# A change to a kernel

A Trainium2 kernel in Tile. Each change is traced through the code before it is run; then its result is given, and at the end why.

## The kernel

This version passes the check below. Parts that the changes do not touch are left out, as marked.

~~~python
from contextlib import ExitStack
import numpy as np
import concourse.bass as bass
import concourse.tile as tile
from concourse import mybir
from concourse._compat import with_exitstack
F32 = mybir.dt.float32
BF16 = mybir.dt.bfloat16
I32 = mybir.dt.int32
AF = mybir.ActivationFunctionType
ALU = mybir.AluOpType
AX = mybir.AxisListType
PSUM = bass.MemoryType.PSUM
DRAM = bass.MemoryType.DRAM
P = 128
NB = 4
T = 1024
NT = 8
D = 128
def _constants():
    i = np.arange(P)
    row, col = i[:, None], i[None, :]
    parts = []
    def rows(a):
        a = np.asarray(a, np.float32)
        return np.ascontiguousarray(np.broadcast_to(a.reshape(1, -1), (P, a.size)))
    parts.append(("ident", np.eye(P)))
    parts.append(("tri", row <= col))
    parts.append(("neg_ssd", np.where(col >= row, 0.0, -1e30)))
    parts.append(("tril", col < row))
# ... lines 31 to 39 stand in the diff
    ang = (np.arange(T, dtype=np.float32)[:, None] * inv_freq[None, :]).astype(np.float32)
    tile_major = lambda a: a.reshape(NT, P, 4).transpose(1, 0, 2).reshape(P, NT * 4)
    parts.append(("cos", tile_major(np.cos(ang))))
    parts.append(("sin", tile_major(np.sin(ang))))
    parts.append(("kinv", rows(1.0 / np.arange(1, 17))))
    parts.append(("kidx", rows(np.arange(1, 17))))
    parts.append(("before", rows(np.tril(np.ones((8, 8)), -1))))
    parts.append(("freqs", rows(np.float32(1.0) / np.power(np.float32(10000.0), np.arange(16, dtype=np.float32) / np.float32(16.0)))))
    pick = np.zeros((P, 8, P))
    for e in range(8):
        pick[e, e, :] = 1.0
    parts.append(("pick", pick.reshape(P, -1)))
    at, where = 0, {}
    for name, a in parts:
        where[name] = (at, a.shape[1])
        at += a.shape[1]
    return np.concatenate([np.asarray(a, np.float32) for _, a in parts], axis=1), where
CONST, CONST_AT = _constants()
def weave(*parts):
    at = [[0.0, n, gen, 1.0 / steps] for n, (gen, steps) in enumerate(parts)]
    while at:
        first = min(at)
        if next(first[2], at) is at:
            at.remove(first)
        first[0] += first[3]
def drain(gen):
    for _ in gen:
        pass
class Kit:
    def __init__(self, tc, const_sb):
# ... lines 70 to 72 left out
        self.ident = self.c("ident")
    def c(self, name):
        at, n = CONST_AT[name]
        return self.const_sb[:, at : at + n]
    def copy(self, out, in_):
        self.n_copy += 1
        if self.n_copy % 2:
            self.nc.vector.tensor_copy(out, in_)
        else:
            self.nc.scalar.copy(out, in_)
    def transpose_tiles(self, ps, tag, sources, dst, evac=None):
        for at in range(0, len(sources), 4):
            group = sources[at : at + 4]
            pt = ps.tile([P, 4, P], F32, tag=tag, name="pt")
            for n, src in enumerate(group):
                self.nc.tensor.transpose(pt[:, n, :], src, self.ident)
            (evac or self.copy)(
                dst[:, at * P : (at + len(group)) * P],
                pt[:, : len(group), :].rearrange("p n c -> p (n c)"),
            )
    def layernorm(self, pool, x, out, eps, n_tiles=NT):
        nc = self.nc
        st = pool.tile([P, n_tiles, 6], F32, tag="ln_st", name="ln_st")
        mv = pool.tile([P, n_tiles, 2], F32, tag="ln_mv", name="ln_mv")
        rs = pool.tile([P, n_tiles], F32, tag="ln_rs", name="ln_rs")
        for t in range(n_tiles):
            nc.vector.bn_stats(st[:, t, :], x[:, t, :])
            nc.vector.bn_aggr(mv[:, t, :], st[:, t, :])
        nc.scalar.activation(rs, mv[:, :, 1], AF.Sqrt, bias=eps)
        nc.vector.reciprocal(rs, rs)
        off = pool.tile([P, n_tiles], F32, tag="ln_off", name="ln_off")
        nc.vector.scalar_tensor_tensor(off, mv[:, :, 0], -1.0, rs, op0=ALU.mult, op1=ALU.mult)
        for t in range(n_tiles):
            nc.scalar.activation(out[:, t, :], x[:, t, :], AF.Identity, bias=off[:, t : t + 1], scale=rs[:, t : t + 1])
# ... lines 107 to 111 left out
        nc.scalar.activation(e, e, AF.Exp, scale=-1.0)
        nc.scalar.activation(e, e, AF.Ln, bias=1.0)
        nc.vector.scalar_tensor_tensor(out, x, 0.0, e, op0=ALU.max, op1=ALU.add)
    def fp4(self, pool, x, out, n_blocks, rows=P, tag=""):
# ... lines 116 to 118 left out
        wide = lambda a: a.unsqueeze(2).to_broadcast([rows, n_blocks, 16])
        amax, scale, rs = small("amax"), small("scale"), small("rs")
# ... lines 121 to 127 left out
        sign = b
# ... lines 129 to 138 left out
        half = amax
# ... lines 140 to 142 left out
    def top2(self, pool, score, n_tiles, tag):
# ... lines 144 to 148 left out
        before = self.c("before").rearrange("p (e j) -> p e j", j=8)
# ... lines 150 to 153 left out
        flat = lambda a: a.rearrange("p t e j -> p t (e j)")
        wide = self.c("before").unsqueeze(1).to_broadcast([P, n_tiles, 64])
# ... lines 156 to 158 left out
        two = pool.tile([P, n_tiles, 8], F32, tag=tag + "_two", name="two")
        nc.vector.tensor_scalar(two, rank, 2.0, None, op0=ALU.is_lt)
        return two
    def update(self, x, s, g):
        self.nc.gpsimd.tensor_tensor(s, s, g, ALU.mult)
        self.nc.gpsimd.tensor_tensor(x, x, s, ALU.add)
# ... lines 165 to 170 left out
    nc, W = k.nc, {}
# ... lines 172 to 188 left out
        W[name] = w.tile([P, 4], F32, tag=name, name=name)
        bcast_row(nc, nc.sync, W[name], I[src])
    for name, src in (("fg", "L0_ffn_w_gate"), ("fu", "L0_ffn_w_up")):
        W[name] = raw.tile([P, 3, D], F32, tag=name, name=name)
# ... lines 193 to 197 left out
def prepare0(k, w, W, ps):
# ... lines 199 to 201 left out
    k.transpose_tiles(ps, "tr", [W["win"]], W["winT"])
    W["zdtT"] = w.tile([P, 260], F32, tag="zdtT", name="zdtT")
    W["xbcT"] = w.tile([P, 512], F32, tag="xbcT", name="xbcT")
    k.transpose_tiles(ps, "tr", [W["wzx"][:, c, :] for c in (0, 1)], W["zdtT"], one_scale)
    k.transpose_tiles(ps, "tr", [W["wzx"][:, c, :] for c in (2, 3, 4, 5)], W["xbcT"], one_scale)
    pt = ps.tile([P, 512], F32, tag="tr", name="pt")
# ... lines 208 to 217 left out
    with k.tc.tile_pool(name="q0", bufs=1) as qp:
        for name in ("fg", "fu"):
            W[name + "T"] = w.tile([P, 352], F32, tag=name + "T", name=name + "T")
# ... lines 221 to 224 left out
            drain(k.fp4(qp, third, third, 8, rows=96, tag="s"))
            pt = ps.tile([P, 512], F32, tag="tr", name="pt")
# ... lines 227 to 233 left out
        pt = ps.tile([P, 512], F32, tag="tr", name="pt")
# ... lines 235 to 238 left out
HT = NT // 2
def layer0(k, W, x_all, eps5, ps):
    nc, tc = k.nc, k.tc
    with tc.tile_pool(name="l0c", bufs=1) as keep, tc.tile_pool(name="l0", bufs=2) as p1, tc.tile_pool(name="l0d", bufs=2) as p2:
# ... lines 243 to 246 left out
        units = [(half, b) for half in range(2) for b in range(NB)]
# ... lines 248 to 250 left out
            xn = p2.tile([P, HT, D], F32, tag="xn", name="xn")
# ... lines 252 to 258 left out
        now = start(*units[0])
        drain(upto(now[3]))
# ... lines 261 to 270 left out
    xnT = p1.tile([P, HT * P], F32, tag="xnT", name="xnT")
    k.transpose_tiles(ps, "tr", [xn[:, t, :] for t in range(HT)], xnT)
# ... lines 273 to 280 left out
    wide = lambda name: k.c(name)[:, 16 * half : 16 * half + 16].rearrange("p (t f) -> p t f", f=4).unsqueeze(2).to_broadcast([P, 4, 16, 4])
# ... lines 282 to 294 left out
    nc.scalar.activation(ss, ss, AF.Sqrt, bias=eps5, scale=1.0 / D)
# ... lines 296 to 300 left out
    k.transpose_tiles(ps, "tr", [hq[:, t, :] for t in range(HT)], hT)
# ... lines 302 to 318 left out
        xp = p2.tile([P, 3 + HT * P], F32, tag="xp", name="xp")
# ... lines 320 to 337 left out
        pt = ps.tile([P, 4, P], F32, tag="tr", name="pt")
# ... lines 339 to 357 left out
    wide = lambda a: a.unsqueeze(2).to_broadcast([P, 16, 64])
# ... lines 359 to 361 left out
        heads = xs[:, t, :].rearrange("p (h d) -> p h d", d=64)
# ... lines 363 to 367 left out
        at = slice(c * P, (c + 1) * P)
        pr = ps.tile([P, 4, P], F32, tag="mm", name="pr")
# ... lines 370 to 380 left out
        py = ps.tile([P, 512], F32, tag="mm", name="py")
# ... lines 382 to 417 left out
    nc.scalar.activation(ss2, ss2, AF.Sqrt, bias=eps5, scale=1.0 / 256)
# ... lines 419 to 421 left out
        k.transpose_tiles(ps, "tr", [sz[:, t, 0:P], sz[:, t, P:256]], yT.rearrange("p c n -> p (c n)"))
        po = ps.tile([P, 512], F32, tag="o", name="po")
# ... lines 424 to 435 left out
        k.transpose_tiles(ps, "tr", [xq[:, 0, :], xq[:, 1, :]], xqT)
# ... lines 437 to 447 left out
        yield from k.fp4(p2, blocks(hm), blocks(hm), 44, tag="h")
        yield
        po = ps.tile([P, 4, D], F32, tag="o", name="po")
        for t in range(2):
            pt = ps.tile([P, 4, P], F32, tag="tr", name="pt")
# ... lines 453 to 464 left out
    nc, W = k.nc, {}
# ... lines 466 to 468 left out
    W["bias"] = w.tile([P, 3, 16, 8], F32, tag="bias1", name="bias1")
# ... lines 470 to 495 left out
def layer1(k, W, x_all, eps5, ps):
    nc, tc = k.nc, k.tc
    with tc.tile_pool(name="l1", bufs=1) as p1, tc.tile_pool(name="l1d", bufs=2) as p2:
# ... lines 499 to 501 left out
        units = [(half, b) for half in range(2) for b in range(NB)]
# ... lines 503 to 505 left out
            xn = p2.tile([P, HT, D], F32, tag="xn", name="xn")
            k.layernorm(p2, x, xn, eps5, HT)
            xnT = p2.tile([P, HT * P], F32, tag="xnT", name="xnT")
            k.transpose_tiles(ps, "tr", [xn[:, t, :] for t in range(HT)], xnT)
# ... lines 510 to 514 left out
                k.transpose_tiles(ps, "tr", [masked], maskedT)
# ... lines 516 to 520 left out
        now = start(*units[0])
        drain(upto(now[3]))
# ... lines 523 to 558 left out
def heads1(k, W, p1, p2, ps, xnT, maskedT, s, keep):
    nc = k.nc
    R = 4 * 16
# ... lines 562 to 570 left out
        heads = lambda n: qkv[:, t, n, :].rearrange("p (h d) -> p h d", d=8)
# ... lines 572 to 578 left out
    rows = lambda a: a.rearrange("p (r n) -> p r n", n=16)
    wide = lambda a: a.unsqueeze(2).to_broadcast([P, R, 16])
    srt = yield from sort16(k, p2, scf, R)
    new = lambda name: p2.tile([P, R * 16], F32, tag=name, name=name)
# ... lines 583 to 623 left out
def moe1(k, W, p1, p2, ps, xnT, g):
# ... lines 625 to 630 left out
    two = k.top2(p2, logit, HT, "m1")
# ... lines 632 to 641 left out
    for e in range(8):
# ... lines 643 to 652 left out
        po = ps.tile([P, 4, D], F32, tag="o", name="po")
# ... lines 654 to 663 left out
def load2(k, w, raw, I):
    nc, W = k.nc, {}
    a = lambda name: I["L2_attn_" + name]
    f = lambda name: I["L2_ffn_" + name]
    def new(name, shape, src, dtype=F32):
        W[name] = w.tile(shape, dtype, tag=name, name=name)
        nc.sync.dma_start(out=W[name], in_=src)
# ... lines 671 to 676 left out
    new("qw", [P, 2, 256], a("Q_w").rearrange("(c p) n -> p c n", p=P))
    new("outw", [P, 2, D], a("out_w").rearrange("(c p) n -> p c n", p=P))
    new("cw", [P, 2, 4], a("conv_w").rearrange("(c p) k -> p c k", p=P))
    W["ro"] = w.tile([P, 256], F32, tag="ro", name="ro")
    for b in range(NB):
# ... lines 682 to 685 left out
        W[name] = w.tile([P, n], F32, tag=name, name=name)
        col_load(nc, nc.sync, W[name], a(src))
    for name, src, n in (("vb", a("in_proj_b")[768:800], 32), ("gb", a("gate_b"), 112), ("ldt", a("log_dt_scale"), 16)):
        W[name] = w.tile([P, n], F32, tag=name, name=name)
# ... lines 690 to 699 left out
def prepare2(k, w, W, ps):
    nc = k.nc
    W["upT"] = w.tile([P, 8 * 176], BF16, tag="upT", name="upT")
# ... lines 703 to 705 left out
    W["gateT"] = w.tile([P, 8], F32, tag="gateT", name="gateT")
    up, dn, sup = W["up"], W["dn"], W["sup"]
    k.transpose_tiles(ps, "tr", [up[:, c, :] for c in range(11)], W["upT"])
    for e in range(9):
        pt = ps.tile([P, 2, P], F32, tag="tr", name="pt")
        nc.tensor.transpose(pt[:, 0, :], dn[:, e, 0:128], k.ident)
        nc.tensor.transpose(pt[0:48, 1, :], dn[:, e, 128:176], k.ident)
        dst = W["dnT"][:, e] if e < 8 else W["sdnT"]
        k.copy(dst[:, 0, :], pt[:, 0, :])
        k.copy(dst[0:48, 1, :], pt[0:48, 1, :])
    pt = ps.tile([P, 184], F32, tag="tr", name="pt")
    nc.tensor.transpose(pt[:, 0:128], sup[:, 0, :], k.ident)
    nc.tensor.transpose(pt[:, 128:176], sup[0:48, 1, :], k.ident[0:48, 0:48])
    nc.tensor.transpose(pt[:, 176:184], W["gate8"], k.ident[0:8, 0:8])
    k.copy(W["supT"], pt[:, 0:176])
    k.copy(W["gateT"], pt[:, 176:184])
    W["outd"] = w.tile([P, 2, D], F32, tag="outd", name="outd")
# ... lines 723 to 729 stand in the diff
        wide = lambda name: dram.tile([P, NB * NT, D], F32, tag=name, name=name)
        xd, rd, gd = wide("xd"), wide("rd"), wide("gd")
        szd = dram.tile([P, 2, NB * T], F32, tag="szd", name="szd")
        kd = dram.tile([256, NB * T], F32, tag="kd", name="kd")
        qd = dram.tile([256, NB * T], F32, tag="qd", name="qd")
        small = lambda name, shape=(P, 512): keep.tile(list(shape), F32, tag=name, name=name)
        cosp, sinp, outg = small("cosp"), small("sinp"), small("outg")
        coef = {name: small(name) for name in ("bias0", "bias1", "scale", "decay")}
        o = small("o", (P, T))
        late = ExitStack()
        with tc.tile_pool(name="l2g", bufs=1, side="right") as gp:
            raw = {
                "V": gp.tile([P, 32, 32], F32, tag="V", name="V"),
                "G": gp.tile([P, 7, 32, 16], F32, tag="G", name="G"),
                "N": gp.tile([P, 2, 32, 16], F32, tag="N", name="N"),
            }
            with tc.tile_pool(name="l2p", bufs=1) as p1, tc.tile_pool(name="l2pd", bufs=2) as p2:
                xn = p1.tile([P, NB * NT, D], F32, tag="xn", name="xn")
                for b in range(NB):
                    k.layernorm(p2, x_all[:, tokens(b), :], xn[:, tokens(b), :], eps5)
                    nc.sync.dma_start(out=xd[:, tokens(b), :], in_=xn[:, tokens(b), :])
                project2(k, W, p1, p2, ps, xn, rd, szd, kd, qd, raw)
            f1 = late.enter_context(tc.tile_pool(name="l2f", bufs=1))
            f2 = late.enter_context(tc.tile_pool(name="l2fd", bufs=2))
            experts = experts2(k, W, f1, f2, ps, xd, gd)
            with tc.tile_pool(name="l2m", bufs=1) as mp:
                gates2(k, W, mp, ps, raw, cosp, sinp, outg, coef, experts)
        with late, tc.tile_pool(name="l2s1", bufs=1) as p1, tc.tile_pool(name="l2s", bufs=2) as p2, \
                tc.tile_pool(name="l2sd", bufs=2, space=DRAM) as dram2:
            scan2(k, p1, p2, ps, dram2, kd, qd, coef, o, experts)
        with tc.tile_pool(name="l2o", bufs=2) as p2:
            retT = p2.tile([P, T], F32, tag="retT", name="retT")
            retrieve2(k, p2, ps, o, cosp, sinp, outg, retT)
            for b in range(NB):
                sz = p2.tile([P, 2, T], F32, tag="szb", name="szb")
                nc.sync.dma_start(out=sz, in_=szd[:, :, b * T : (b + 1) * T])
                g = p2.tile([P, NT, D], F32, tag="g", name="g")
                nc.sync.dma_start(out=g, in_=gd[:, tokens(b), :])
                resid = p2.tile([P, NT, D], F32, tag="resid", name="resid")
# ... lines 769 to 774 stand in the diff
        if b < NB:
            xn = p1.tile([P, NT, D], F32, tag="xn", name="xn")
            nc.scalar.dma_start(out=xn, in_=xd[:, b * NT : (b + 1) * NT, :])
            return xn
    xn = load(0)
    for b in range(NB):
        xnT = p1.tile([P, T], F32, tag="xnT", name="xnT")
        k.transpose_tiles(ps, "tr", [xn[:, t, :] for t in range(NT)], xnT)
        xn = load(b + 1)
        yield
        g = p1.tile([P, NT, D], F32, tag="g", name="g")
        yield from moe2(k, W, p1, p2, ps, xnT, g)
        nc.scalar.dma_start(out=gd[:, b * NT : (b + 1) * NT, :], in_=g)
def moe2(k, W, p1, p2, ps, xnT, g):
    nc = k.nc
    pl = ps.tile([P, 64], F32, tag="o", name="pl")
    for t in range(NT):
        nc.tensor.matmul(pl[:, 8 * t : 8 * t + 8], xnT[:, t * P : (t + 1) * P], W["gateT"], start=True, stop=True)
# ... lines 793 to 795 left out
    nc.vector.tensor_tensor(biased, score, W["ebias"].unsqueeze(1).to_broadcast([P, NT, 8]), ALU.add)
    two = k.top2(p1, biased, NT, "m2")
    nc.vector.tensor_tensor(score, score, two, ALU.mult)
    yield
    for half in range(2):
        tok = slice(half * 512, (half + 1) * 512)
        pt = ps.tile([P, 4, P], F32, tag="tr", name="pt")
        for t in range(4):
            nc.tensor.transpose(pt[0:8, t, :], score[:, 4 * half + t, :], k.ident)
        sT = p2.tile([8, 512], F32, tag="sT", name="sT")
        k.copy(sT, pt[0:8].rearrange("p n c -> p (n c)"))
        yield
        h = p1.tile([P, 8, 2, 512], BF16, tag="h", name="h")
        def weighted(e):
# ... lines 810 to 812 left out
            nc.vector.tensor_tensor(xin, xnT[:, tok], pb, ALU.mult)
            return xin
        ahead = weighted(0)
        for e in range(8):
            yield
            xin, ahead = ahead, weighted(e + 1) if e < 7 else None
            for c, n in ((0, 128), (1, 48)):
                ph = ps.tile([P, 512], F32, tag="mm", name="ph")
                first = e * 176 + c * 128
                nc.tensor.matmul(ph[0:n], W["upT"][:, first : first + n], xin, start=True, stop=True)
# ... lines 823 to 832 left out
        po = ps.tile([P, 4, D], F32, tag="o", name="po")
# ... lines 834 to 842 left out
def project2(k, W, p1, p2, ps, xn, rd, szd, kd, qd, raw):
# ... lines 844 to 852 left out
    for b in range(NB):
        xg = p1.tile([P, 2, 3 + T], F32, tag="xg", name="xg")
        nc.vector.memset(xg[:, :, 0:3], 0.0)
        for half in range(2):
            tok = slice(b * T + half * 512, b * T + half * 512 + 512)
# ... lines 858 to 862 left out
            k.transpose_tiles(ps, "tr", [xr[:, n, :] for n in range(4)], xrT, weigh)
# ... lines 864 to 868 left out
            kk = p2.tile([P, 2, 512], F32, tag="kk", name="kk")
# ... lines 870 to 872 left out
            for c in range(2):
                at = 3 + half * 512
# ... lines 875 to 895 left out
            for n, t in enumerate(tiles):
                part = slice(n * P, (n + 1) * P)
                at = n * 8 + half * 4 + b
                pv = ps.tile([P, 304], F32, tag="o", name="pv")
# ... lines 900 to 919 left out
    new = lambda name: mp.tile([P, 512], F32, tag=name, name=name)
    G = [raw["G"][:, n].rearrange("p t h -> p (t h)") for n in range(7)]
    heads = lambda a: a.rearrange("p (t h) -> p t h", h=16)
# ... lines 923 to 943 left out
    nc.scalar.activation(det, ah, AF.Square, bias=1.0)
# ... lines 945 to 972 left out
    k.transpose_tiles(ps, "tr", block(c), pc)
    next(beside, None)
    k.transpose_tiles(ps, "tr", block(s), psn)
# ... lines 976 to 1001 left out
    k.transpose_tiles(ps, "tr", block(qc), cosp)
    next(beside, None)
    k.transpose_tiles(ps, "tr", block(qs), sinp)
# ... lines 1005 to 1032 left out
        k.transpose_tiles(ps, "tr", block(src), coef[name])
CH = 8
# ... lines 1035 to 1042 left out
    new = lambda name, shape: p1.tile(shape, F32, tag=name, name=name)
# ... lines 1044 to 1051 left out
    gp.tensor_tensor(pre, pre, coef["scale"], ALU.mult)
# ... lines 1053 to 1055 left out
        first = v if n == 0 else gp
# ... lines 1057 to 1070 left out
        gp.tensor_tensor(F, F, coef["scale"][:, cols].unsqueeze(1).to_broadcast([P, CH - 1, P]), ALU.mult)
# ... lines 1072 to 1105 left out
def scan2(k, p1, p2, ps, dram, kd, qd, coef, o, beside):
    nc = k.nc
    v = nc.vector
    whole = p1.tile([P, 512 // CH], F32, tag="whole", name="whole")
# ... lines 1110 to 1124 left out
    st = ps.tile([P, 512], F32, tag="st", name="st")
    S = st[:, 256:273]
    v.memset(S[:, 0:16], 0.0)
    v.memset(S[:, 16:17], 1.0)
    last = None
    def states(i, w):
        nonlocal last
        at = slice(i * P, (i + 1) * P)
        kt, qt = p2.tile([P, 16, P], F32, tag="kt", name="kt"), p1.tile([P, 16, P], F32, tag="qt", name="qt")
        for dst, src in ((kt, kd), (qt, qd)):
# ... lines 1135 to 1150 left out
            more = p2.tile([P, 16], F32, tag="first", name="first")
# ... lines 1152 to 1154 left out
        flat = lambda a: a.rearrange("p d t -> p (d t)")
        v.tensor_tensor_scan(flat(hist), flat(mz), flat(hist), 0.0, ALU.mult, ALU.add)
        last = p2.tile([P, 16], F32, tag="last", name="last")
# ... lines 1158 to 1161 left out
    before = None
    for i in range(NT):
# ... lines 1164 to 1166 left out
        for c in range(NC):
            if c % (NC // 2) == 0:
                part = slice(c * CH, c * CH + P // 2)
                ktc, kdc = p2.tile([P, 17, P // 2], F32, tag="ktc", name="ktc"), p2.tile([P, 16, P // 2], F32, tag="kdc", name="kdc")
                for s in range(2):
                    row = slice(64 * s, 64 * s + 64)
# ... lines 1173 to 1192 left out
        before = states(i, w)
        next(before)
    for _ in range(3):
        next(before, None)
    for _ in beside:
        pass
def retrieve2(k, p2, ps, o, cosp, sinp, outg, retT):
    nc = k.nc
    O = p2.tile([P, 8, 2, 64], F32, tag="O", name="O")
    k.transpose_tiles(ps, "tr", [o[:, (n % 2 * 4 + n // 2) * P :][:, 0:P] for n in range(NT)], O.rearrange("p a s c -> p (a s c)"))
    wide = lambda a: a.rearrange("p (a c) -> p a c", c=64)
# ... lines 1204 to 1212 left out
    tiles = [ret[:, 2 * tt4 + half].rearrange("p c s -> p (c s)") for half in range(2) for tt4 in range(4)]
    k.transpose_tiles(ps, "tr", tiles, retT)
def out2(k, W, p2, ps, b, retT, sz, resid, eps5):
    nc = k.nc
    y = p2.tile([P, 2, T], F32, tag="y", name="y")
    st = p2.tile([P, 2, 2, 6], F32, tag="st", name="st")
    mv = p2.tile([P, 2, 2], F32, tag="mv", name="mv")
    rows = slice(32 * b, 32 * b + 32)
    for c in range(2):
        for half in range(2):
            tok = slice(half * 512, (half + 1) * 512)
# ... lines 1224 to 1230 left out
    flat = p2.tile([P, 4], F32, tag="flat", name="flat")
# ... lines 1232 to 1238 left out
    scale = p2.tile([P, 2], F32, tag="scale", name="scale")
    shift = p2.tile([P, 2], F32, tag="shift", name="shift")
    nc.scalar.activation(scale, pm[:, 2:4], AF.Sqrt, bias=eps5)
    nc.vector.reciprocal(scale, scale)
    nc.vector.tensor_tensor(scale, scale, W["gnw"], ALU.mult)
    nc.vector.tensor_tensor(shift, scale, pm[:, 0:2], ALU.mult)
    nc.vector.tensor_tensor(shift, W["gnb"], shift, ALU.subtract)
    for c in range(2):
        nc.vector.tensor_scalar(y[:, c, :], y[:, c, :], scale[:, c : c + 1], shift[:, c : c + 1], op0=ALU.mult, op1=ALU.add)
        nc.gpsimd.tensor_tensor(y[:, c, :], y[:, c, :], sz[:, c, :], ALU.mult)
    for half in range(2):
        po = ps.tile([P, 4, D], F32, tag="o", name="po")
        for t in range(4):
            at = (4 * half + t) * P
            for c in range(2):
                nc.tensor.matmul(po[:, t, :], y[:, c, at : at + P], W["outw"][:, c, :], start=(c == 0), stop=(c == 1))
        r = resid[:, 4 * half : 4 * half + 4, :]
        nc.vector.tensor_tensor(r, r, po, ALU.add)
INV3 = 1.0 / 8 ** 0.5
def load3(k, w, I):
    nc, W = k.nc, {}
    for name in ("Wq", "Wk", "Wv", "Wp"):
# ... lines 1261 to 1264 left out
    W["rel"] = w.tile([P, 2, D], F32, tag="rel", name="rel")
    nc.sync.dma_start(out=W["rel"], in_=I["L3_attn_rel_embed"].rearrange("(c p) d -> p c d", p=P))
# ... lines 1267 to 1273 left out
    return a.rearrange("p (i j r) -> p i j r", j=4, r=32)[:, :, :, 0:8]
def heads_of(a):
    return a.rearrange("p (i j d) -> p i j d", j=4, d=8)
def prepare3(k, w, W, ps):
    nc = k.nc
    new = lambda name, shape: w.tile(shape, F32, tag=name, name=name)
    for name in ("Wq", "Wk"):
        W[name + "T"] = new(name + "T", [P, 512])
        nc.vector.memset(W[name + "T"], 0.0)
        pt = ps.tile([P, P], F32, tag="tr", name="pt")
# ... lines 1284 to 1292 stand in the diff
    with k.tc.tile_pool(name="pad3", bufs=1) as rp:
        pad = rp.tile([P, 2, 512], F32, tag="pad", name="pad")
        nc.vector.memset(pad, 0.0)
        for c in range(2):
            for i in range(4):
                nc.gpsimd.tensor_copy(spread(pad[:, c, :])[:, i], heads_of(W["rel"][:, c, :])[:, i])
        for i in range(4):
            k.transpose_tiles(ps, "tr", [pad[:, c, i * P : (i + 1) * P] for c in (0, 1)], W["emb"][:, i, :])
        e0 = rp.tile([P, 4], F32, tag="e0", name="e0")
        nc.vector.tensor_copy(e0, W["emb"][:, :, 0])
        for i in range(4):
            nc.vector.tensor_scalar(W["emb"][:, i, :], W["emb"][:, i, :], e0[:, i : i + 1], None, op0=ALU.subtract)
        nc.vector.tensor_scalar(W["emb"][:, :, 0], e0, -1.0, None, op0=ALU.mult)
        for name in ("gate", "up", "down"):
            f = rp.tile([P, 3, D], F32, tag="f" + name, name="f" + name)
# ... lines 1308 to 1438 stand in the diff
    low = [p2.tile([P, 3], F32, tag=f"low{j}", name="low") for j in range(4)]
    least = [3e38] * 4
    plain = max(0, t - 4) * P
    for first in range(0, n, 512):
        last = min(first + 512, n)
# ... lines 1444 to 1450 stand in the diff
            if first < plain:
                nc.vector.tensor_scalar(
                    neg[:, 0:plain], sc[:, j, 0:plain], -INV3, None, op0=ALU.mult, op1=ALU.min, accum_out=m[:, 0:1]
                )
                least[j] = m[:, 0:1]
            begin = max(first, plain)
            slot = 4 - t + begin // P
# ... lines 1458 to 1497 stand in the diff
            tag: stack.enter_context(tc.tile_pool(name=f"{name}_{tag}", bufs=n, space=PSUM)) for tag, n in bufs.items()
        }
    def tile(self, shape, dtype, tag, name):
        return self.pools[tag].tile(shape, dtype, tag=tag, name=name)
@with_exitstack
def tile_kernel(ctx: ExitStack, tc: tile.TileContext, I, out):
    nc = tc.nc
    const = ctx.enter_context(tc.tile_pool(name="const", bufs=1))
    n_const = CONST_AT["pick"][0]
    const_sb = const.tile([P, n_const], F32, tag="const_sb", name="const_sb")
    nc.sync.dma_start(out=const_sb, in_=I["const"][:, 0:n_const])
# ... lines 1509 to 1515 stand in the diff
        ps = PsumTags(st, tc, {"mm": 4, "tr": 2, "o": 2}, "ps0")
        with tc.tile_pool(name="raw0", bufs=1) as raw0:
            W = load0(k, w0, raw0, I)
            src = I["L0_attn_x"].rearrange("b (t p) d -> p b t d", p=P)
            for b in range(NB):
                nc.sync.dma_start(out=x_all[:, b * NT : (b + 1) * NT, :], in_=src[:, b])
            W1 = load1(k, w1, I)
            prepare0(k, w0, W, ps)
        layer0(k, W, x_all, eps5, ps)
    with tc.tile_pool(name="w2", bufs=1) as w2:
        with tc.tile_pool(name="raw2", bufs=1) as raw2:
            W2 = load2(k, w2, raw2, I)
            with ExitStack() as st:
                ps = PsumTags(st, tc, {"mm": 4, "tr": 2, "o": 2}, "ps1")
                prepare1(k, w1, W1, ps)
                layer1(k, W1, x_all, eps5, ps)
            right.close()
            st2 = ExitStack()
# ... lines 1534 to 1547 stand in the diff
    nc = bacc.Bacc("TRN2", target_bir_lowering=False, num_devices=1)
    arrays, I = {}, {}
    for name, a in list(inputs.items()) + [("const", CONST)]:
        a = np.ascontiguousarray(a)
        arrays[f"in_{name}"] = a
        I[name] = nc.dram_tensor(f"in_{name}", a.shape, mybir.dt.from_np(a.dtype), kind="ExternalInput").ap()
    out = nc.dram_tensor("out_0", (NB, T, D), F32, kind="ExternalOutput").ap()
    with tile.TileContext(nc) as tc:
        tile_kernel(tc, I, out)
    r = run_bass_kernel_spmd(nc, [arrays], core_ids=[0])
    return r.results[0]["out_0"]
~~~

## The check

Each version is built for the chip and then run in the instruction-level simulator with its race detector on. The run must end, and the outputs must be finite and agree with the reference within bounds. A version can fail by a data race, a semaphore race, a deadlock, NaN or inf, wrong values, a read of memory that it has not written, or a refusal by the build. The simulator fills memory that was never written with NaN and refuses most reads of bytes that still belong to an earlier tile. Tile gives a tile its slot at its first write; tiles of one tag take their slots in the order in which the code first writes them, while other ready work may be reordered; a deadlock over slots is found when the kernel is built.

## Change 1, to the kernel above

~~~diff
--- before.py
+++ after.py
@@ -31,9 +31,9 @@
     parts.append(("bd8", np.kron(np.eye(16), np.ones((8, 8)))))
     parts.append(("bd16", np.kron(np.eye(8), np.full((16, 16), 1.0 / 16.0))))
     parts.append(("ones", np.ones((P, P))))
-    parts.append(("neg_causal", np.where(col > row, -1e9 * np.sqrt(8.0), 0.0)))
-    parts.append(("upper", col > row))
-    parts.append(("offdiag", col != row))
+    parts.append(("sel3", (row // 32 == col // 8 % 4) & (row // 8 % 4 == col // 32)))
+    parts.append(("of_a", (row // 8 % 4) == np.arange(4)[None, :]))
+    parts.append(("of_t", (row % 8) == np.arange(8)[None, :]))
     parts.append(("sel16", (row // 16) == np.arange(8)[None, :]))
     parts.append(("rep8", np.where(row < 8, (col % 8) == row, 0.0)))
     inv_freq = (np.float32(1.0) / np.power(np.float32(10000.0), np.arange(0, 8, 2, dtype=np.float32) / np.float32(8.0))).astype(np.float32)
@@ -723,7 +723,7 @@
     for c in range(2):
         nc.vector.tensor_scalar(W["outd"][:, c, :], W["outw"][:, c, :], W["dpar"][:, c : c + 1], None, op0=ALU.mult)
     nc.scalar.activation(W["ldt"], W["ldt"], AF.Exp)
-def layer2(k, W, x_all, eps5, ps):
+def layer2(k, W, x_all, eps5, ps, x3):
     nc, tc = k.nc, k.tc
     tokens = lambda b: slice(b * NT, (b + 1) * NT)
     with tc.tile_pool(name="l2", bufs=1) as keep, tc.tile_pool(name="l2dram", bufs=1, space=DRAM) as dram:
@@ -769,6 +769,7 @@
                 nc.sync.dma_start(out=resid, in_=rd[:, tokens(b), :])
                 out2(k, W, p2, ps, b, retT, sz, resid, eps5)
                 k.update(x_all[:, tokens(b), :], resid, g)
+                nc.sync.dma_start(out=x3[:, tokens(b), :], in_=x_all[:, tokens(b), :])
 def experts2(k, W, p1, p2, ps, xd, gd):
     nc = k.nc
     def load(b):
@@ -1284,9 +1285,18 @@
         nc.tensor.transpose(pt, W[name], k.ident)
         for i in range(4):
             k.copy(spread(W[name + "T"])[:, i], heads_of(pt)[:, i])
-    for name in ("Wv", "Wp"):
-        W[name + "T"] = new(name + "T", [P, D])
-        k.transpose_tiles(ps, "tr", [W[name]], W[name + "T"])
+    W["WvT"] = new("WvT", [P, D])
+    k.transpose_tiles(ps, "tr", [W["Wv"]], W["WvT"])
+    W["WpB"] = new("WpB", [P, 4, 4, D])
+    with k.tc.tile_pool(name="wide3", bufs=1) as rp:
+        wide = rp.tile([P, 4, 4, 4, 8], F32, tag="wide", name="wide")
+        for a in range(4):
+            nc.gpsimd.tensor_copy(wide[:, :, :, a, :], W["Wp"].rearrange("p (i j d) -> p i j d", j=4, d=8))
+        for i in range(4):
+            pt = ps.tile([P, P], F32, tag="tr", name="pt")
+            nc.tensor.transpose(pt, wide[:, i].rearrange("p j a d -> p (j a d)"), k.ident)
+            for a in range(4):
+                nc.vector.tensor_scalar(W["WpB"][:, i, a, :], pt, k.c("of_a")[:, a : a + 1], None, op0=ALU.mult)
     W["bpw"] = new("bpw", [P, D])
     nc.gpsimd.tensor_copy(W["bpw"], W["bp"])
     W["emb"] = new("emb", [P, 4, 256])
@@ -1308,131 +1318,162 @@
             nc.vector.tensor_scalar(f, W[name], 1.0 / 127.0, None, op0=ALU.mult)
             W[name + "T"] = new(name + "T", [P, 3, D])
             k.transpose_tiles(ps, "tr", [f[:, c, :] for c in range(3)], W[name + "T"].rearrange("p c d -> p (c d)"))
-VW = 9
-def layer3(k, W, x_all, out, eps5, ps):
+def layer3(k, W, x3, out, eps5, ps):
     nc, tc = k.nc, k.tc
-    dst = out.rearrange("b (t p) d -> p b t d", p=P)
     with ExitStack() as st:
         pool = lambda name, bufs, **kw: st.enter_context(tc.tile_pool(name=name, bufs=bufs, **kw))
-        p1, p2, dram = pool("l3", 1), pool("l3d", 2), pool("rel3", 2, space=DRAM)
-        deep = {"S": pool("l3s", 8), "prob": pool("l3p", 4)}
-        v9 = p1.tile([P, NT, 16 * VW + 23], F32, tag="v9", name="v9")
-        nc.vector.memset(v9, 0.0)
-        nc.vector.memset(v9[:, :, 0 : 16 * VW].rearrange("p t (h d) -> p t h d", d=VW)[:, :, :, 8:9], 1.0)
-        for b in range(NB):
-            x = x_all[:, b * NT : (b + 1) * NT, :]
-            xn = p1.tile([P, NT, D], F32, tag="xn", name="xn")
-            k.layernorm(p2, x, xn, eps5)
-            xnT = p1.tile([P, T], F32, tag="xnT", name="xnT")
-            k.transpose_tiles(ps, "tr", [xn[:, t, :] for t in range(NT)], xnT)
-            g = p1.tile([P, NT, D], F32, tag="g", name="g")
-            ffn3(k, W, p1, ps, xnT, g)
-            s = p1.tile([P, NT, D], F32, tag="s", name="s")
-            attention3(k, W, p1, p2, deep, ps, dram, xnT, v9, s)
-            k.update(x, s, g)
-            nc.sync.dma_start(out=dst[:, b], in_=x)
-def ffn3(k, W, p1, ps, xnT, g):
-    nc = k.nc
-    h = p1.tile([P, 4, T], F32, tag="k", name="h")
-    for c in range(3):
-        pgu = ps.tile([P, 2, 2, 512], F32, tag="sc", name="pgu")
-        for n, name in enumerate(("gateT", "upT")):
-            for half in range(2):
-                tok = slice(half * 512, (half + 1) * 512)
-                nc.tensor.matmul(pgu[:, n, half, :], W[name][:, c, :], xnT[:, tok], start=True, stop=True)
-        flat = lambda n: pgu[:, n].rearrange("p a c -> p (a c)")
-        nc.scalar.activation(h[:, c, :], flat(0), AF.Silu)
-        nc.vector.tensor_tensor(h[:, c, :], h[:, c, :], flat(1), ALU.mult)
+        p1, p2, dram = pool("l3", 1), pool("l3d", 2), pool("rel3", 3, space=DRAM)
+        deep = {"rel": pool("l3r", 3), "S": pool("l3s", 5), "T": pool("l3t", 5)}
+        vb = [p1.tile([P, 32, 4, 4, 8], F32, tag=f"vb{n}", name="vb") for n in range(2)]
+        for v in vb:
+            nc.gpsimd.memset(v, 0.0)
+        units = [(b, i, t) for b in range(NB) for i in range(4) for t in range(NT)]
+        batch, group, flats, rels = {}, {}, {}, {}
+        def begin(b):
+            batch[b] = begin3(k, W, p2, deep, ps, dram, x3, b, eps5)
+        def project(n):
+            if n < 4 * NB:
+                b, i = divmod(n, 4)
+                group[n] = project3(k, W, p2, deep, ps, batch[b], vb[n % 2], i)
+        def ahead(n):
+            if n < len(units):
+                b, i, t = units[n]
+                if t % 2 == 0:
+                    flats[n // 2] = relative3(k, W, p1, ps, dram, group[4 * b + i]["q"], i, t // 2)
+                rels[n] = shear3(k, deep, flats[n // 2], t)
+        def scores(n):
+            if n < len(units):
+                b, i, t = units[n]
+                return scores3(k, p2, deep, ps, group[4 * b + i], rels[n], t)
+        begin(0)
+        project(0)
+        for n in range(3):
+            ahead(n)
+        now = scores(0)
+        weights = o = None
+        for n, (b, i, t) in enumerate(units):
+            at = 4 * b + i
+            S, now = now, scores(n + 1)
+            if t % 2 == 0:
+                weights = [deep["T"].tile([P, 2, T], F32, tag="T", name="wT") for _ in range(4)]
+            for j in range(4):
+                nc.vector.transpose(weights[j][:, t % 2, 0 : (t + 1) * P], S[j][:, 0 : (t + 1) * P])
+            if t == 0:
+                o = ps.tile([P, 8, 32], F32, tag="o", name="po")
+            if t % 2:
+                weigh3(k, weights, vb[at % 2], o, t // 2)
+            if t == 2 and i == 1 and b + 1 < NB:
+                begin(b + 1)
+            if t == 3:
+                project(at + 1)
+            if t == NT - 1:
+                if i == 0:
+                    batch[b]["on"] = p1.tile([P, 4, 256], F32, tag="on", name="on")
+                finish3(k, p2, ps, o, group[at]["sums"], batch[b]["on"][:, i, :])
+                if i == 3:
+                    end3(k, W, deep, ps, batch[b], out[b])
+            ahead(n + 3)
+def begin3(k, W, p2, deep, ps, dram, x3, b, eps5):
+    nc = k.nc
+    x = p2.tile([P, 2, 4, D], F32, tag="x", name="x")
     for half in range(2):
-        po = ps.tile([P, 4, D], F32, tag="tr", name="po")
         for t in range(4):
-            at = (4 * half + t) * P
-            for c in range(3):
-                nc.tensor.matmul(po[:, t, :], h[:, c, at : at + P], W["downT"][:, c, :], start=(c == 0), stop=(c == 2))
-        nc.scalar.activation(g[:, 4 * half : 4 * half + 4, :], po, AF.Silu)
-def attention3(k, W, p1, p2, deep, ps, dram, xnT, v9, s):
-    nc = k.nc
-    q = p1.tile([P, 4, 1 + T], F32, tag="q", name="q")
-    nc.vector.memset(q[:, :, 0:1], 0.0)
-    kk = p1.tile([P, 4, T], F32, tag="k", name="k")
-    for dst, name in ((q[:, :, 1:], "WqT"), (kk, "WkT")):
-        for ii in range(2):
-            pp = ps.tile([P, 2, T], F32, tag="sc", name="pp")
-            for i in range(2):
-                for half in range(2):
-                    tok = slice(half * 512, (half + 1) * 512)
-                    n = 2 * ii + i
-                    nc.tensor.matmul(pp[:, i, tok], W[name][:, n * P : (n + 1) * P], xnT[:, tok], start=True, stop=True)
-            nc.vector.tensor_copy(dst[:, 2 * ii, :], pp[:, 0, :])
-            nc.scalar.copy(dst[:, 2 * ii + 1, :], pp[:, 1, :])
+            at = b * NT + 4 * half + t
+            nc.sync.dma_start(out=x[32 * t : 32 * t + 32, half], in_=x3[:, at, :].rearrange("(a i) d -> i a d", i=32))
+    wide = lambda name: deep["T"].tile([P, 2, T], F32, tag="T", name=name)
+    xn = wide("xn")[:, 0, :].rearrange("p (n d) -> p n d", d=D)
+    k.layernorm(p2, x.rearrange("p h a d -> p (h a) d"), xn, eps5)
+    xnT = p2.tile([P, T], F32, tag="xnT", name="xnT")
+    for half in range(2):
+        pt = ps.tile([P, 4, P], F32, tag="tr", name="pt")
+        for a in range(4):
+            nc.tensor.transpose(pt[:, a, :], xn[:, 4 * half + a, :], k.ident)
+        dst = xnT[:, half * 512 : (half + 1) * 512].rearrange("p (t a i) -> p a t i", t=4, a=4)
+        k.copy(dst, pt.rearrange("p a (t i) -> p a t i", i=32))
     pv = ps.tile([P, 2 * NT, D], F32, tag="sc", name="pv")
     for t in range(NT):
         nc.tensor.matmul(pv[:, t, :], xnT[:, t * P : (t + 1) * P], W["WvT"], start=True, stop=True)
-    nc.vector.tensor_copy(
-        v9[:, :, 0 : 16 * VW].rearrange("p t (h d) -> p t h d", d=VW)[:, :, :, 0:8],
-        pv[:, 0:NT].rearrange("p t (h d) -> p t h d", d=8),
-    )
-    o = p1.tile([P, NT, D], F32, tag="oo", name="oo")
-    units = [(i, t) for i in range(4) for t in range(NT)]
-    rels = {}
-    def ahead(n):
-        if n < len(units) and n % 2 == 0:
-            rels[n // 2] = relative3(k, W, p2, ps, dram, q, units[n][0], units[n][1] // 2)
-    ahead(0)
-    ahead(2)
-    S = scores3(k, p2, deep, ps, q, kk, rels[0], *units[0])
-    po = None
-    for n, (i, t) in enumerate(units):
-        if n + 1 < len(units):
-            now = scores3(k, p2, deep, ps, q, kk, rels[(n + 1) // 2], *units[n + 1])
-        if t % 4 == 0:
-            po = ps.tile([P, 4, P], F32, tag="o", name="po")
-        weigh3(k, deep, ps, v9, S, po, i, t)
-        if t % 4 == 3:
-            finish3(k, p2, ps, po, o, i, t // 4)
-        ahead(n + 3)
-        S = now
-    oT = p1.tile([P, T], F32, tag="oT", name="oT")
-    k.transpose_tiles(ps, "tr", [o[:, t, :] for t in range(NT)], oT)
-    pp = ps.tile([P, 2 * NT, D], F32, tag="sc", name="pp")
-    for t in range(NT):
-        nc.tensor.matmul(pp[:, t, :], oT[:, t * P : (t + 1) * P], W["WpT"], start=True, stop=True)
-    nc.vector.tensor_tensor(s, pp[:, 0:NT], W["bpw"].unsqueeze(1).to_broadcast([P, NT, D]), ALU.add)
-def relative3(k, W, p2, ps, dram, q, i, pair):
-    nc = k.nc
-    r = p2.tile([P, 4, 2, 256], F32, tag="r", name="r")
+    v = wide("v")[:, 0, :].rearrange("p (n d) -> p n d", d=D)
+    nc.scalar.copy(v, pv[:, 0:NT])
+    vd = dram.tile([T, D], F32, tag="vd", name="vd")
+    nc.sync.dma_start(out=vd.rearrange("(t p) d -> p t d", p=P), in_=v)
+    g = p2.tile([P, 2, 4, D], F32, tag="g", name="g")
+    for half in range(2):
+        ffn3(k, W, wide("h").rearrange("p a c -> p (a c)")[:, 0:1536], ps, xnT, g, half)
+    return {"x": x, "xnT": xnT, "vd": vd, "g": g}
+def ffn3(k, W, h, ps, xnT, g, half):
+    nc = k.nc
+    h = h.rearrange("p (c t) -> p c t", c=3)
+    tok = xnT[:, half * 512 : (half + 1) * 512].rearrange("p (t a i) -> p a t i", t=4, a=4)
+    for c in range(3):
+        pgu = ps.tile([P, 4, 512], F32, tag="sc", name="pgu")
+        for n, name in enumerate(("gateT", "upT")):
+            nc.tensor.matmul(pgu[:, n, :].rearrange("p (a t i) -> p a t i", a=4, t=4), W[name][:, c, :], tok, start=True, stop=True)
+        nc.scalar.activation(h[:, c, :], pgu[:, 0, :], AF.Silu)
+        nc.vector.tensor_tensor(h[:, c, :], h[:, c, :], pgu[:, 1, :], ALU.mult)
+    po = ps.tile([P, 4, D], F32, tag="tr", name="po")
+    for a in range(4):
+        for c in range(3):
+            nc.tensor.matmul(po[:, a, :], h[:, c, a * P : (a + 1) * P], W["downT"][:, c, :], start=(c == 0), stop=(c == 2))
+    nc.scalar.activation(g[:, half], po, AF.Silu)
+def project3(k, W, p2, deep, ps, seq, vb, i):
+    nc = k.nc
+    q = p2.tile([P, 1 + T], F32, tag="q", name="q")
+    kk = p2.tile([P, T], F32, tag="k", name="k")
+    nc.gpsimd.memset(q[:, 0:1], 0.0)
+    pp = ps.tile([P, 2, T], F32, tag="sc", name="pp")
+    for n, name in enumerate(("WqT", "WkT")):
+        for half in range(2):
+            tok = slice(half * 512, (half + 1) * 512)
+            nc.tensor.matmul(pp[:, n, tok], W[name][:, i * P : (i + 1) * P], seq["xnT"][:, tok], start=True, stop=True)
+    nc.scalar.copy(q[:, 1:], pp[:, 0, :])
+    nc.scalar.copy(kk, pp[:, 1, :])
+    v = deep["T"].tile([P, 2, T], F32, tag="T", name="vr")[:, 0, :].rearrange("p (n c) -> p n c", c=32)
+    for a in range(4):
+        rows = slice(32 * a, 32 * a + 32)
+        nc.sync.dma_start(out=v[rows], in_=seq["vd"].rearrange("(n r) d -> r n d", r=32)[:, :, 32 * i : 32 * i + 32])
+        nc.gpsimd.tensor_copy(vb[rows, :, :, a, :], v[rows].rearrange("p n (j d) -> p n j d", d=8))
+    return {"q": q, "k": kk, "sums": p2.tile([P, 4, NT], F32, tag="sums", name="sums")}
+def relative3(k, W, p1, ps, dram, q, i, pair):
+    nc = k.nc
+    r = p1.tile([P, 4, 2, 256], F32, tag="r", name="r")
     for jp in range(2):
         js = (2 * jp, 2 * jp + 1)
         pr = [ps.tile([P, 2, 256], F32, tag="tr", name="pr") for _ in js]
         for m in range(2):
             for j, to in zip(js, pr):
                 at, t = slice(32 * j, 32 * j + 8), 2 * pair + m
-                nc.tensor.matmul(to[:, m, :], q[at, i, t * P : (t + 1) * P], W["emb"][at, i, :], start=True, stop=True)
+                nc.tensor.matmul(to[:, m, :], q[at, t * P : (t + 1) * P], W["emb"][at, i, :], start=True, stop=True)
         for j, to in zip(js, pr):
             nc.scalar.copy(r[:, j], to)
-    flat = dram.tile([8, P, 384], F32, tag="flat", name="flat")
-    rows, r8 = flat.rearrange("n p u -> p n u"), r.rearrange("p j m u -> p (j m) u")
-    nc.sync.dma_start(out=rows[:, :, 0:256], in_=r8)
-    nc.sync.dma_start(out=rows[:, :, 256:384], in_=r8[:, :, 0:P])
+    flat = dram.tile([2, 4, P, 384], F32, tag="flat", name="flat")
+    rows, r8 = flat.rearrange("m j p u -> p j m u"), r
+    for m in range(2):
+        nc.sync.dma_start(out=rows[:, :, m, 0:256], in_=r8[:, :, m])
+        nc.sync.dma_start(out=rows[:, :, m, 256:384], in_=r8[:, :, m, 0:P])
+    return flat
+def shear3(k, deep, flat, t):
+    nc = k.nc
     base = flat[:]
-    rel = p2.tile([P, 8, 5, P], F32, tag="rel", name="rel")
-    shear = lambda n: bass.AP(base.tensor, base.offset + P, [(383, P), (P * 384, 8), (1, n)])
+    rel = deep["rel"].tile([P, 4, 5, P], F32, tag="rel", name="rel")
+    shear = lambda n: bass.AP(base.tensor, base.offset + t % 2 * 4 * P * 384 + P, [(383, P), (P * 384, 4), (1, n)])
     nc.sync.dma_start(out=rel[:, :, 3:5, :].rearrange("p n s c -> p n (s c)"), in_=shear(256))
-    if pair:
+    if t >= 3:
         nc.sync.dma_start(out=rel[:, :, 1, :], in_=shear(P))
     def select(slot, sign, op, fill):
         nc.gpsimd.affine_select(
             out=rel[:, :, slot, :], in_=rel[:, :, 4, :], compare_op=op, fill=fill,
-            base=0, pattern=[[0, 8], [-sign, P]], channel_multiplier=sign,
+            base=0, pattern=[[0, 4], [-sign, P]], channel_multiplier=sign,
         )
-    if pair >= 1:
+    if t >= 2:
         select(2, 1, ALU.not_equal, 0.0)
-    if pair >= 2:
+    if t >= 4:
         select(0, -1, ALU.is_gt, 0.0)
     select(4, 1, ALU.is_ge, -1e9 * 8 ** 0.5)
     return rel
-def scores3(k, p2, deep, ps, q, kk, rel, i, t):
-    nc = k.nc
+def scores3(k, p2, deep, ps, group, rel, t):
+    nc = k.nc
+    q, kk = group["q"], group["k"]
     n = (t + 1) * P
     at = lambda j: slice(32 * j, 32 * j + 8)
     S = [deep["S"].tile([P, T], F32, tag="S", name="neg") for _ in range(4)]
@@ -1444,7 +1485,7 @@
         sc = ps.tile([P, 4, 512], F32, tag="sc", name="score")
         for j in range(4):
             nc.tensor.matmul(
-                sc[:, j, 0 : last - first], q[at(j), i, 1 + t * P : 1 + n], kk[at(j), i, first:last], start=True, stop=True
+                sc[:, j, 0 : last - first], q[at(j), 1 + t * P : 1 + n], kk[at(j), first:last], start=True, stop=True
             )
         for j in range(4):
             neg, m = S[j], low[j]
@@ -1458,40 +1499,54 @@
             here = m[:, 1:2] if first == 0 else m[:, 2:3]
             nc.vector.tensor_tensor_reduce(
                 out=neg[:, begin:last], in0=sc[:, j, begin - first : last - first],
-                in1=rel[:, 2 * j + t % 2, slot : slot + (last - begin) // P, :].rearrange("p s c -> p (s c)"),
+                in1=rel[:, j, slot : slot + (last - begin) // P, :].rearrange("p s c -> p (s c)"),
                 scale=-INV3, scalar=least[j], op0=ALU.add, op1=ALU.min, accum_out=here,
             )
             least[j] = here
     for j in range(4):
-        nc.gpsimd.tensor_scalar(S[j][:, 0:n], S[j][:, 0:n], -1.0, least[j], op0=ALU.mult, op1=ALU.add)
+        nc.scalar.activation(
+            S[j][:, 0:n], S[j][:, 0:n], AF.Exp, bias=least[j], scale=-1.0, accum_out=group["sums"][:, j, t : t + 1]
+        )
     return S
-def weigh3(k, deep, ps, v9, S, po, i, t):
-    nc = k.nc
-    for jb in range(t + 1):
-        pt = ps.tile([P, 4, P], F32, tag="tr", name="pt")
+def weigh3(k, weights, vb, o, pair):
+    nc = k.nc
+    both, second = range(0, 8 * pair + 4), range(8 * pair + 4, 8 * pair + 8)
+    for kb in [*both[:-1], *second, both[-1]]:
+        m = slice(1, 2) if kb in second else slice(0, 2)
         for j in range(4):
-            nc.tensor.transpose(pt[:, j, :], S[j][:, jb * P : (jb + 1) * P], k.ident)
-        prob = deep["prob"].tile([P, 4, P], F32, tag="prob", name="prob")
-        nc.scalar.activation(prob, pt, AF.Exp)
-        for j in range(4):
-            first = VW * (4 * i + j)
             nc.tensor.matmul(
-                po[32 * j : 32 * j + 32, t % 4, :], v9[:, jb, first : first + 32], prob[:, j, :], start=(jb == 0), stop=(jb == t)
+                o[32 * j : 32 * j + 32, 2 * pair + m.start : 2 * pair + 2, :], vb[:, kb, j].rearrange("p a d -> p (a d)"),
+                weights[j][:, m, 32 * kb : 32 * kb + 32], start=(kb == 0), stop=(kb == both[-1]),
             )
-def finish3(k, p2, ps, po, o, i, half):
-    nc = k.nc
-    oc = p2.tile([P, 4, P], F32, tag="oc", name="oc")
-    nc.vector.tensor_copy(oc, po)
-    pt = ps.tile([P, 4, P], F32, tag="tr", name="pt")
-    for t in range(4):
-        nc.tensor.transpose(pt[:, t, :], oc[:, t, :], k.ident)
-    heads = pt.rearrange("p t (j r) -> p t j r", r=32)
-    total = p2.tile([P, 4, 4], F32, tag="total", name="total")
-    nc.vector.reciprocal(total, heads[:, :, :, 8])
+def finish3(k, p2, ps, o, sums, on):
+    nc = k.nc
+    nc.vector.reciprocal(sums, sums)
+    turned = p2.tile([P, 32], F32, tag="turned", name="turned")
+    nc.vector.transpose(turned, sums.rearrange("p j t -> p (j t)"))
+    by_t = p2.tile([P, 8, 32], F32, tag="by_t", name="by_t")
     nc.vector.tensor_tensor(
-        o[:, 4 * half : 4 * half + 4, 32 * i : 32 * i + 32].rearrange("p t (j d) -> p t j d", d=8), heads[:, :, :, 0:8],
-        total.unsqueeze(3).to_broadcast([P, 4, 4, 8]), ALU.mult,
+        by_t, turned.unsqueeze(1).to_broadcast([P, 8, 32]), k.c("of_t").unsqueeze(2).to_broadcast([P, 8, 32]), ALU.mult
     )
+    pr = ps.tile([P, 256], F32, tag="tr", name="pr")
+    nc.tensor.matmul(pr, k.c("sel3"), by_t.rearrange("p t i -> p (t i)"), start=True, stop=True)
+    nc.scalar.copy(on, o.rearrange("p t i -> p (t i)"))
+    nc.vector.tensor_tensor(on, on, pr, ALU.mult)
+def end3(k, W, deep, ps, seq, out):
+    nc = k.nc
+    s = deep["T"].tile([P, 2, T], F32, tag="T", name="s")[:, 0, :].rearrange("p (h a d) -> p h a d", h=2, a=4)
+    for half in range(2):
+        po = ps.tile([P, 4, D], F32, tag="tr", name="po")
+        for i in range(4):
+            nc.tensor.matmul(
+                po.rearrange("p a d -> p (a d)"), seq["on"][:, i, half * P : (half + 1) * P],
+                W["WpB"][:, i].rearrange("p a d -> p (a d)"), start=(i == 0), stop=(i == 3),
+            )
+        nc.vector.tensor_tensor(s[:, half], po, W["bpw"].unsqueeze(1).to_broadcast([P, 4, D]), ALU.add)
+    k.update(seq["x"], s, seq["g"])
+    for half in range(2):
+        for t in range(4):
+            at = (4 * half + t) * P
+            nc.sync.dma_start(out=out[at : at + P].rearrange("(a i) d -> i a d", i=32), in_=seq["x"][32 * t : 32 * t + 32, half])
 class PsumTags:
     def __init__(self, stack, tc, bufs, name):
         self.pools = {
@@ -1509,7 +1564,11 @@
     k = Kit(tc, const_sb)
     eps5 = const.tile([P, 1], F32, tag="eps5", name="eps5")
     nc.vector.memset(eps5, 1e-5)
-    x_all = const.tile([P, NB * NT, D], F32, tag="x_all", name="x_all")
+    store = ctx.enter_context(tc.tile_pool(name="x3", bufs=1, space=DRAM))
+    x3 = store.tile([P, NB * NT, D], F32, tag="x3", name="x3")
+    whole = ExitStack()
+    xp = whole.enter_context(tc.tile_pool(name="x", bufs=1, side="right"))
+    x_all = xp.tile([P, NB * NT, D], F32, tag="x_all", name="x_all")
     right = ExitStack()
     w1 = right.enter_context(tc.tile_pool(name="w1", bufs=1, side="right"))
     with tc.tile_pool(name="w0", bufs=1) as w0, ExitStack() as st:
@@ -1534,14 +1593,15 @@
             ps = PsumTags(st2, tc, {"mm": 3, "tr": 2, "o": 2, "st": 1}, "ps2")
             prepare2(k, w2, W2, ps)
         with st2:
-            layer2(k, W2, x_all, eps5, ps)
+            layer2(k, W2, x_all, eps5, ps, x3)
     w3 = right.enter_context(tc.tile_pool(name="w3", bufs=1, side="right"))
     W3 = load3(k, w3, I)
-    with right, tc.tile_pool(name="t3", bufs=1) as t3, ExitStack() as st:
+    with whole, right, tc.tile_pool(name="t3", bufs=1) as t3, ExitStack() as st:
         ps = PsumTags(st, tc, {"sc": 1, "tr": 3, "o": 1}, "ps3")
         prepare3(k, t3, W3, ps)
         right.close()
-        layer3(k, W3, x_all, out, eps5, ps)
+        whole.close()
+        layer3(k, W3, x3, out, eps5, ps)
 def kernel(**inputs):
     import concourse.bacc as bacc
     from concourse.bass_utils import run_bass_kernel_spmd
~~~

### Trace

1. Hunks in order.
- `_constants`: three [128,128] masks give way to `sel3` (128 columns), `of_a` (4) and `of_t` (8); offsets after them move.
- `layer2`: new argument `x3`; one DMA per batch from `x_all` to DRAM.
- `prepare3`: `WpT` becomes `WpB` [P,4,4,D], built through pool `wide3`, PSUM tag `tr` and `of_a`.
- `layer3`: new pools, `vb0`/`vb1`, one loop over 128 units; new `begin3`, `project3`, `shear3`, `end3`; tag `T` (5 slots) holds `wT`, `xn`, `v`, `h`, `vr`, `s`.
- `scores3`: `q`, `kk` lose the `i` axis; Exp on ScalarE with `accum_out`.
- `weigh3`, `finish3`: new matmul layout into `o` [P,8,32], tag `o`.
- `tile_kernel`: `x_all` moves into pool `x` on the right side; `whole.close()` follows `right.close()`.

2. Constants. `c(name)` looks offsets up in `CONST_AT`, so moved offsets are harmless. Whether left-out code still names `neg_causal`, `upper` or `offdiag` is not printed.

3. Pool order. On the right side `x` opens before `w1`; `w1` closes, `w3` opens, then `right.close()` precedes `whole.close()`. The order is last in, first out. Which W3 tiles live in `w3` is partly left out; layer3 uses `WqT`, `WkT`, `WvT`, `WpB`, `bpw`, `emb`, `gateT`, `upT`, `downT`; the printed ones are made from `w` = `t3`, and the line that makes `emb` is printed as `new("emb", ...)`.

4. SBUF per partition in layer3. `l3`: `vb` 2×16384, `on` 4096, `r` 8192 = 45056. `l3d` ×2: `x` 4096, `xnT` 4096, `g` 4096, `q` 4100, `k` 4096, `by_t` 1024, small tiles about 700: roughly 22200×2 = 44400. `rel` 3×10240 = 30720; `S` 5×4096 = 20480; `T` 5×8192 = 40960. Sum about 181600. `t3`: 2048+2048+512+8192+512+4096+4608 = 22016, giving 203600. `const_sb` ends before `pick`: ident, tri, neg_ssd, tril, bd8, bd16, ones, sel3, rep8 9×128, plus 4+8+8+32+32+16+16+64+16 = 1348 floats, 5392 bytes. Total about 209000 against about 208 KiB = 212992. The margin is near 4000 bytes, with padding not counted; the printed tiles fit. PSUM: `sc` 4 banks, `tr` 3, `o` 1 = 8.

5. Tag `T`, five slots: can it deadlock? Start: `xn`, `v`, `h`, `h`, `vr`; each is released by readers that need no further `T` slot. At t=0 four `wT` are first written and live until `weigh3` at t=1. At t=2 four new `wT` take slots as those free; they live until `weigh3` at t=3, which needs the t=3 transposes into the same tiles. With `t == 2 and i == 1`, `begin(b + 1)` runs between, with one slot left: `xn`, then `v`, `h`, `h` in turn. `xn` is released after the transposes into `xnT`; `v` after its DMA to `vd`; the first `h` after its down matmuls. Each needs only its predecessor gone, so one slot serves. `vr` at t=3 and `s` at t=7 come after `weigh3`. No cycle.

6. Tag `S`, five slots. `scores(n + 1)` is traced before the transposes of unit n. Four tiles of n are live; `S[0]` of n+1 takes the fifth, `S[1]` waits for transpose j=0 of unit n, traced later on the same VectorE. That transpose needs only Exp of unit n and a `wT` slot; it is ready work, which Tile may move ahead. `wT` slots at even t wait for `weigh3` of the former pair, on TensorE with `o`, not `sc`. The chain resolves. `sc` (one buffer) held by scores n+1 is released once its four `neg` are written, which the above allows. At t=2, i=1, `pv` asks for `sc` after scores(3) in code order, fine.

7. Tags `rel` (3) and `r` (1). `ahead(0..2)` fill three slots; `ahead(n + 3)` needs rel[n] released, read by scores(n), traced earlier. `q`, `k`, `sums` have two buffers: `project(at + 1)` at t=3 needs group at−1 finished, which holds. `ahead` for the next group's t=0 comes at t=5, after `project`. `vb[(at+1) % 2]` is rewritten after group at−1's last `weigh3`. `on` (1 buffer) is first written at i=0, t=7, after `end3` of the former batch. Closed.

8. `shear3` slots against reads. `slot = 4 - t + begin // P`, `plain = max(0, t-4)*P`. t=0 reads slot 4; t=1 slots 3–4; t=2 slots 2–4 (`t >= 2` writes 2); t=3 slots 1–4 (`t >= 3` loads 1); t=4: first=0 slots 0–3, first=512 slot 4; t=7: begin=384 slot 0, then slots 1–4. Every slot read is written. The last shear address for m=1: 196608+128+127·383+3·49152+255 = 393088 < 393216. Offsets touch u from 1 to 383, all written by the two DMAs per m.

9. Unwritten reads in `weigh3`. `weights[j][:, t % 2, 0:(t+1)*P]`: for pair p, m=0 holds (2p+1)·128 columns, that is kb < 8p+4, matching `both`; m=1 holds kb < 8p+8, matching `second`. Pair 3 reaches kb=31, the last of `vb`'s 32. Closed.

10. Meaning of the block transpose. The Trainium skill, VectorE: DVE Perf Modes, says VectorE transposes 32×32 blocks only. So `weights[32a+kk, 32kb+qi]` = S[32a+qi, 32kb+kk]. `vb` rows 32a+r hold v[32n+r] in block a, zero elsewhere from the memset, so output partition 32j+8a+d, column qi gets query 32a+qi. Correct.

11. Accumulation in bank `o`. Each j writes its own quadrant. The Trainium skill, PSUM — Partial Sum Buffer, states that a first matmul clears the bits of the whole bank on its quadrants, not the data. Pair 1's `start=(kb == 0)` clears bits over pair 0's finished columns; those are not accumulated again and stay readable. At kb=0 both m columns are written, so `second` adds onto set bits. All row positions are 0 with K=128, so no row-tile conflict. `finish3` reads all 8×32 columns, written by pairs 0–3.

12. Normalisation. `turned[32a + 8j + t, qi]` = 1/sum of (query 32a+qi, j, t). `sel3[row, col]` needs row//32 = col//8%4 (a) and row//8%4 = col//32 (j); `of_t` keeps row%8 = t. Output partition 32j+8a+d, column (t, qi) gets exactly one term. Exp with `scale=-1.0, bias=least` gives exp(least − neg), as before. `sums[:, j, t]` is written for all 32 entries before t=7 ends.

13. Token order. `x[32t+i, half, a]` = token (4half+t)·128+32a+i; `xnT` is written as `p a t i` into `(t a i)`, natural order. `ffn3` yields h columns (a,t,i), so `po[:, a]` has partitions (t,i), matching `x`. In `end3`, columns `half*P:` of `on` are (t,qi); `WpB[32j+8a'+d, i, a]` = Wp^T row 32i+8j+d masked to a'=a, so output (a,D) matches `s`. The final DMA inverts the load. GpSimd copies start at partitions 0, 32, 64, 96.

14. No fault was followed to a failure. The riskiest accesses are the SBUF total near the limit and the single free `T` slot during `begin(b + 1)`, closed by the one-after-another release in step 5; `second` onto open bits is closed by `start=(kb == 0)` covering both m. The forecast is a pass, with a build refusal the next likeliest.

Verdict before the run: it passes the check (chance of passing: 62 in 100).

### Result

The version passed the check. It also gave the right result on a Trainium2 chip.

## Why change 1 passed

A near version failed with a data race:

~~~text
PsumBankConflict: PSUM bank conflict (core 0): PE WRITE(pr_13305) and the earlier PE WRITE(pr_13305) both use PSUM bank 6, partitions 0-31, and nothing orders them: the earlier instruction is PE instruction #4091 and engine PE is only synchronized with PE instructions through #4090. PSUM collision: two Tensor Engine matmuls from different row tiles (stationary operands at SBUF partitions 0 and 64, tiling mode 32x128) write the same PSUM bank quadrant (partitions 0-127 and 0-127) without ordering. The PE array runs different row tiles of one tiling mode concurrently; on trn2 this is NRT error 1004 (PSUM_COLLISION) at 4 or more fp32 columns per matmul and silently wrong sums at 1-2 columns.
[cut]
~~~

From that version to this one (the hunks that bear on the fault; 2 others are left out):

~~~diff
--- before.py
+++ after.py
@@ -1433,20 +1435,27 @@
         nc.gpsimd.tensor_copy(vb[rows, :, :, a, :], v[rows].rearrange("p n (j d) -> p n j d", d=8))
     return {"q": q, "k": kk, "sums": p2.tile([P, 4, NT], F32, tag="sums", name="sums")}
-def relative3(k, W, p2, deep, ps, dram, q, i, t):
-    nc = k.nc
-    r = p2.tile([P, 4, 256], F32, tag="r", name="r")
-    pr = [ps.tile([P, 2, 256], F32, tag="tr", name="pr") for _ in range(2)]
-    for j in range(4):
-        at = slice(32 * j, 32 * j + 8)
-        nc.tensor.matmul(pr[j % 2][:, j // 2, :], q[at, t * P : (t + 1) * P], W["emb"][at, i, :], start=True, stop=True)
-    for n in range(2):
-        nc.scalar.copy(r.rearrange("p (m n) u -> p n m u", n=2)[:, n], pr[n])
-    flat = dram.tile([4, P, 384], F32, tag="flat", name="flat")
-    rows = flat.rearrange("n p u -> p n u")
-    nc.sync.dma_start(out=rows[:, :, 0:256], in_=r)
-    nc.sync.dma_start(out=rows[:, :, 256:384], in_=r[:, :, 0:P])
+def relative3(k, W, p1, ps, dram, q, i, pair):
+    nc = k.nc
+    r = p1.tile([P, 4, 2, 256], F32, tag="r", name="r")
+    for jp in range(2):
+        js = (2 * jp, 2 * jp + 1)
+        pr = [ps.tile([P, 2, 256], F32, tag="tr", name="pr") for _ in js]
+        for m in range(2):
+            for j, to in zip(js, pr):
+                at, t = slice(32 * j, 32 * j + 8), 2 * pair + m
+                nc.tensor.matmul(to[:, m, :], q[at, t * P : (t + 1) * P], W["emb"][at, i, :], start=True, stop=True)
+        for j, to in zip(js, pr):
+            nc.scalar.copy(r[:, j], to)
+    flat = dram.tile([2, 4, P, 384], F32, tag="flat", name="flat")
+    rows, r8 = flat.rearrange("m j p u -> p j m u"), r
+    for m in range(2):
+        nc.sync.dma_start(out=rows[:, :, m, 0:256], in_=r8[:, :, m])
+        nc.sync.dma_start(out=rows[:, :, m, 256:384], in_=r8[:, :, m, 0:P])
+    return flat
+def shear3(k, deep, flat, t):
+    nc = k.nc
     base = flat[:]
     rel = deep["rel"].tile([P, 4, 5, P], F32, tag="rel", name="rel")
-    shear = lambda n: bass.AP(base.tensor, base.offset + P, [(383, P), (P * 384, 4), (1, n)])
+    shear = lambda n: bass.AP(base.tensor, base.offset + t % 2 * 4 * P * 384 + P, [(383, P), (P * 384, 4), (1, n)])
     nc.sync.dma_start(out=rel[:, :, 3:5, :].rearrange("p n s c -> p n (s c)"), in_=shear(256))
     if t >= 3:
~~~

The easiest place to break is `relative3`, where small matmuls (four per call in the near version, eight in the passing one) use stationary operands at partitions 0, 32, 64 and 96 (`slice(32 * j, 32 * j + 8)`), that is, four row tiles. The deciding rule is in the Trainium skill, PSUM — Partial Sum Buffer: unordered TensorE writes from different row tiles of one tiling mode into one bank and quadrant collide, with error 1004 from 4 fp32 columns. The message states the same rule.

The near version wrote `pr[j % 2][:, j // 2, :]`. A `[P, 2, 256]` fp32 tile is 2048 bytes per partition, one bank. So j=0 and j=2 both wrote `pr[0]`, 256 columns each. That matches the message: one tile, `pr_13305`, on both sides, operands at partitions 0 and 64. Separate columns did not protect them.

The passing version makes `pr = [ps.tile(...) for _ in js]` and pairs tiles with heads by `zip(js, pr)`. Each j has its own one-bank tile, and the two halves `to[:, m, :]` come from the same row tile. A reused `tr` slot is rewritten only after `nc.scalar.copy(r[:, j], to)` has read it. The kernel before change 1 had this same one-tile-per-j layout. `scores3` holds likewise: `sc[:, j, ...]` of `[P, 4, 512]` is one bank per j.

The trace in hindsight. Steps 5 to 7 (slots of `T`, `S`, `rel`) and 9 to 13 (layout) carried the forecast; the sums of step 4 (about 209000 against about 208 KiB) and the address 393088 of step 8 recount correctly.

The gap: step 11 tested row tiles only in `weigh3`. No step checked the banks of `relative3` or `scores3`, and `relative3` is where the near version failed; step 14 named other risks.

Steps 2 and 3 rested on left-out lines, step 4 on a rough figure for small tiles and padding, step 6 on Tile moving ready transposes ahead. The pass settles these: the build found space, no missing constant and no slot cycle.

To carry over. When a change regroups matmuls whose stationary operands start at different partitions (32·j), list the PSUM tile and bank that each j writes, and check that no two row tiles of one tiling mode write the same quadrant of one bank with nothing ordering them, even in separate columns.
